# A change to a kernel

A Trainium2 kernel in raw Bass. Each change is traced through the code before it is run; then its result is given, and at the end why.

## The inputs

The reference program's inputs, by name, type and shape:

~~~text
L0_attn_x: float32 [2, 2048, 256]
L0_attn_Wq: float32 [2, 128, 256]
L0_attn_Wk: float32 [128, 256]
L0_attn_Wv: float32 [128, 256]
L0_attn_Wo: float32 [256, 256]
L0_ffn_Wg: float32 [256, 8]
L0_ffn_bg: float32 [8]
L0_ffn_Wt: float32 [256, 1]
L0_ffn_bt: float32 [1]
L0_ffn_W1: float32 [8, 256, 1024]
L0_ffn_b1: float32 [8, 1024]
L0_ffn_W2: float32 [8, 1024, 256]
L0_ffn_b2: float32 [8, 256]
L0_c: float32 [2, 256]
L0_wmod: float32 [256, 1536]
~~~

## The kernel

This version passes the check below. Parts that the changes do not touch are left out, as marked.

~~~python
from contextlib import ExitStack
import concourse.bass as bass
from concourse import mybir
F32 = mybir.dt.float32
F32R = mybir.dt.float32r
ALU = mybir.AluOpType
ACT = mybir.ActivationFunctionType
AX_X = mybir.AxisListType.X
P = 128
B, T, D = 2, 2048, 256
HS, NH = 128, 2
E, FF = 8, 1024
KD = D // P
NT = T // P
TILES = B * NT
FT = FF // P
UNIT = 4
UTOK = UNIT * P
UNITS = TILES // UNIT
QKV = (NH + 2) * HS
ROT = (NH + 1) * HS
SCALE = float(HS) ** -0.5
EPS = 1e-5
XS = 6
NG = E + 1
MAX_THRESHOLD = 0.125
def groups_of(t):
    return (t + 2) // 2
def blocks_of(t, g):
    return range(2 * g, min(2 * g + 2, t + 1))
def step_stages(s):
    ok = lambda t: 0 <= t < NT
    pv = []
    if ok(s - 1):
        n = groups_of(s - 1)
        pv = [("T", s - 1, 0)]
        for g in range(1, n):
            pv.append(("T", s - 1, g))
            pv.append(("PV", s - 1, g - 1))
        pv.append(("PV", s - 1, n - 1))
    half = max(3, (len(pv) // 4) * 2 + 1)
    stages = [("normT", s)] * (ok(s + 2) or ok(s - 3))
    stages += pv[:1]
    stages += [("O", s - 2)] * ok(s - 2)
    stages += [("scores", s, 0)] * ok(s)
    stages += pv[1:2]
    stages += [("softmax", s, 0)] * ok(s)
    stages += [("qkv", s + 1)] * ok(s + 1)
    stages += [("gate", s - 3)] * ok(s - 3)
    stages += [("hT", s + 2)] * ok(s + 2)
    stages += pv[2:half]
    stages += [("h2", s - 3)] * ok(s - 3)
    stages += [("rope", s + 1)] * ok(s + 1)
    stages += [("Y", s - 2)] * ok(s - 2)
    stages += [("norm", s)] * (ok(s + 3) or ok(s - 2))
    stages += [("scores", s, 1)] * ok(s)
    stages += pv[half:half + 4]
    stages += [("softmax", s, 1)] * ok(s)
    stages += [("rotT", s + 1)] * ok(s + 1)
    stages += pv[half + 4:]
    stages += [("xn", s)] * (ok(s + 3) or ok(s - 2))
    return [(*stage, 0)[:3] for stage in stages]
PLAN = [stage for s in range(-3, NT + 3) for stage in step_stages(s)]
def count_stages():
    at, total = {}, {}
    for kind, t, g in PLAN:
        total[kind] = total.get(kind, 0) + 1
        at[kind, t, g] = total[kind]
    return at, total
AT, TOTAL = count_stages()
def turns(kinds, banks):
    bank, before, last = {}, {}, [None] * banks
    for n, stage in enumerate(stage for stage in PLAN if stage[0] in kinds):
        bank[stage], before[stage] = n % banks, last[n % banks]
        last[n % banks] = stage
    return bank, before
T_BANK, T_BEFORE = turns(("T", "normT"), 2)
_, M_BEFORE = turns(("qkv", "Y", "rotT"), 1)
def adaln_block(nc, x, wqkvT, woT, wgt, bgt, w1, b1, w2, b2, c, wmod, cos, sin, ident, mask, lo_rows, out):
    xf = x.rearrange("b (t p) d -> p (b t) d", p=P)
    of = out.rearrange("b (t p) d -> p (b t) d", p=P)
    x1_dram = nc.dram_tensor("x1_scratch", [P, TILES, D], F32).ap()
    outer = ExitStack()
    with outer:
        def sem(name):
            return outer.enter_context(nc.semaphore(name))
        def psum(name, shape):
            return outer.enter_context(nc.psum_tensor(name, shape, F32))
        def keep(name, shape, dt=F32):
            return outer.enter_context(nc.sbuf_tensor(name, shape, dt))
        score_ps = psum("score_ps", [P, 4, 512])
        tr_ps = psum("tr_ps", [P, 2, 512])
        o_ps = psum("o_ps", [P, 512])
        m_ps = psum("m_ps", [P, 512])
        h2_hi = keep("h2_hi", [P, KD, TILES * P], F32R)
        h2_lo = keep("h2_lo", [P, KD, TILES * P], F32R)
        w1_raw = keep("w1_raw", [P, KD, FF])
        ident_sb = keep("ident_sb", [P, P])
        logits = keep("logits", [P, TILES, NG])
        gates = keep("gates", [P, TILES, E])
        gb_rows = keep("gb_rows", [P, B, D])
        b1_cols = keep("b1_cols", [P, E * FT])
        s_ld = [sem(f"s_ld{i}") for i in range(14)]
        (l_ident, l_c, l_wmod, l_wqkv, l_wo, l_cos, l_sin, l_mask, l_wgt, l_bgt, l_b1, l_w1, l_b2, l_lor) = s_ld
        s_x = [sem(f"s_x{i}") for i in range(XS)]
        s_st = [sem(f"s_st{i}") for i in range(2)]
        s_pre_e = sem("s_pre_e")
        s_pre_a = sem("s_pre_a")
        s_pre_d = sem("s_pre_d")
        s_pre_p = sem("s_pre_p")
        s_batch = sem("s_batch")
        pe_scores, pe_T, pe_PV = sem("pe_scores"), sem("pe_T"), sem("pe_PV")
        pe_qkv, pe_rotT, pe_Y, pe_gate = sem("pe_qkv"), sem("pe_rotT"), sem("pe_Y"), sem("pe_gate")
        pe_normT = sem("pe_normT")
        act_exp, act_T, act_O = sem("act_exp"), sem("act_T"), sem("act_O")
        act_hT, act_qkv, act_V = sem("act_hT"), sem("act_qkv"), sem("act_V")
        act_rot, act_h2, act_ln, act_rstd = sem("act_rot"), sem("act_h2"), sem("act_ln"), sem("act_rstd")
        dve_max, dve_negmax = sem("dve_max"), sem("dve_negmax")
        dve_T, dve_O, dve_rot = sem("dve_T"), sem("dve_O"), sem("dve_rot")
        dve_logits, act_hf = sem("dve_logits"), sem("act_hf")
        dve_recip, dve_y0, dve_x1 = sem("dve_recip"), sem("dve_y0"), sem("dve_x1")
        dve_stats, dve_norm = sem("dve_stats"), sem("dve_norm")
        pool_sin, dve_even = sem("pool_sin"), sem("dve_even")
        pool_cos, dve_odd = sem("pool_cos"), sem("dve_odd")
        pool_hT, pool_V, pool_h2 = sem("pool_hT"), sem("pool_V"), sem("pool_h2")
        pool_ln, dve_xn = sem("pool_ln"), sem("dve_xn")
        s_gate = sem("s_gate")
        s_gexp = sem("s_gexp")
        s_b2 = sem("s_b2")
        s_wst, s_wtr, s_wtc, s_init, s_acc = (sem("s_wst"), sem("s_wtr"), sem("s_wtc"),
                                              sem("s_init"), sem("s_acc"))
        s_first1, s_first2 = sem("s_first1"), sem("s_first2")
        l_w2 = sem("l_w2")
        split_chain, w_split = sem("split_chain"), sem("w_split")
        up_done, up_free, lo_done, h_free = sem("up_done"), sem("up_free"), sem("lo_done"), sem("h_free")
        g_done = sem("g_done")
        down_done, dve_first, dve_evict = sem("down_done"), sem("dve_first"), sem("dve_evict")
        act_evict, pool_first, pool_evict = sem("act_evict"), sem("pool_first"), sem("pool_evict")
        pool_scaled, pool_out = sem("pool_scaled"), sem("pool_out")
        l_x1 = [sem(f"l_x1_{i}") for i in range(2)]
        s_out = [sem(f"s_out{i}") for i in range(2)]
        def wait_alone(eng, *waits):
            waits = [(w, v if isinstance(v, int) else eng.to_reg(v)) for w, v in waits]
            eng.wait_ge(l_ident, 16)
            for w in waits:
                eng.wait_ge(*w)
        attention = ExitStack()
        with attention:
            def sb(name, shape, dt=F32):
                return attention.enter_context(nc.sbuf_tensor(name, shape, dt))
            k_hi, k_lo = sb("k_hi", [P, T], F32R), sb("k_lo", [P, T], F32R)
            v_hi, v_lo = sb("v_hi", [P, NT, HS], F32R), sb("v_lo", [P, NT, HS], F32R)
            probs = sb("probs", [P, 2, NH, T])
            wmod_raw = probs[:, 0, :, :].rearrange("p h t -> p (h t)")[:, 0:KD * 6 * D].rearrange(
                "p (k n) -> p k n", k=KD)
            wqkv_raw = probs[:, 1, 0, 0:KD * QKV].rearrange("p (k n) -> p k n", k=KD)
            s_rows = probs[:, 1, 1, 0:KD * B * P].rearrange("p (k b n) -> p k b n", k=KD, b=B)
            gates_raw = probs[:, 1, 1, 1024:2048].rearrange("p (b n) -> p b n", b=B)
            gates_abs = probs[:, 1, 0, 1024:2048].rearrange("p (b n) -> p b n", b=B)
            pT_hi, pT_lo = sb("pT_hi", [P, 2, 512], F32R), sb("pT_lo", [P, 2, 512], F32R)
            cos_sb, sin_sb = sb("cos_sb", [P, NT, HS // 2]), sb("sin_sb", [P, NT, HS // 2])
            wqkv_hi, wqkv_lo = sb("wqkv_hi", [P, KD, QKV], F32R), sb("wqkv_lo", [P, KD, QKV], F32R)
            wo_raw, wo_ga = sb("wo_raw", [P, NH, D]), sb("wo_ga", [P, NH, D])
            wo_hi, wo_lo = sb("wo_hi", [P, NH, D], F32R), sb("wo_lo", [P, NH, D], F32R)
            ga_rows = sb("ga_rows", [P, B, D])
            mask_raw, mask_r, ident_r = sb("mask_raw", [P, P]), sb("mask_r", [P, P], F32R), sb("ident_r", [P, P], F32R)
            wgt_sb = sb("wgt_sb", [P, KD, NG])
            c_cols = sb("c_cols", [P, KD, B])
            c_exp, c_sig, c_rec, s_cols = (sb(n, [P, KD, B]) for n in ("c_exp", "c_sig", "c_rec", "s_cols"))
            mod_cols = sb("mod_cols", [P, B, 4, KD])
            mod_b = sb("mod_b", [P, 4, KD])
            x_sb = sb("x_sb", [P, XS, D])
            x1_sb, y0_sb = sb("x1_sb", [P, 2, D]), sb("y0_sb", [P, D])
            xn = sb("xn", [P, 2, D])
            hf = sb("hf", [P, 2, KD, P])
            hT_hi, hT_lo = sb("hT_hi", [P, KD, P], F32R), sb("hT_lo", [P, KD, P], F32R)
            qkv = sb("qkv", [P, QKV])
            rot_c, rot_s, rot = sb("rot_c", [P, ROT]), sb("rot_s", [P, ROT]), sb("rot", [P, ROT])
            q_hi, q_lo = sb("q_hi", [P, 2, NH * P], F32R), sb("q_lo", [P, 2, NH * P], F32R)
            o_hi, o_lo = sb("o_hi", [P, NH * P], F32R), sb("o_lo", [P, NH * P], F32R)
            top, neg = sb("top", [P, 2]), sb("neg", [P, 2])
            sums, rsums = sb("sums", [P, 4, NH]), sb("rsums", [P, NH])
            stats, mv = sb("stats", [P, 2, 6]), sb("mv", [P, 2, 2])
            var_eps, ln_v, rs0, rs1, rs2, rs3, rstd = (sb(n, [P, 2]) for n in (
                "var_eps", "ln_v", "rs0", "rs1", "rs2", "rs3", "rstd"))
            ok = lambda t: 0 <= t < NT
            def done(sem_, b, kind, t, g=0, times=1, minus=0):
                return (sem_, b * (TOTAL[kind] * times) + AT[kind, t, g] * times - minus)
            def batch_end(eng, b):
                wait_alone(eng, (act_h2, b * NT + NT), (pool_h2, b * NT + NT), (dve_logits, b * NT + NT),
                           (s_st[0], b * (NT // 2 * 16) + NT // 2 * 16), (s_st[1], b * (NT // 2 * 16) + NT // 2 * 16))
            attention_block = ExitStack()
            block = attention_block.enter_context(nc.Block())
            @block.sync
            def _(sp):
                sp.dma_start(ident_sb[:], ident).then_inc(l_ident, 16)
                sp.dma_start(c_cols[:], c).then_inc(l_c, 16)
                sp.dma_start(wmod_raw, wmod.rearrange("(k p) n -> p k n", p=P)).then_inc(l_wmod, 16)
                sp.dma_start(wqkv_raw, wqkvT.rearrange("(k p) n -> p k n", p=P)).then_inc(l_wqkv, 16)
                sp.dma_start(wo_raw[:], woT.rearrange("(h p) n -> p h n", p=P)).then_inc(l_wo, 16)
                sp.dma_start(cos_sb[:], cos.rearrange("(t p) n -> p t n", p=P)).then_inc(l_cos, 16)
                sp.dma_start(sin_sb[:], sin.rearrange("(t p) n -> p t n", p=P)).then_inc(l_sin, 16)
                sp.dma_start(mask_raw[:], mask).then_inc(l_mask, 16)
                sp.dma_start(wgt_sb[:], wgt.rearrange("(k p) n -> p k n", p=P)).then_inc(l_wgt, 16)
                sp.dma_start(b1_cols[:], b1).then_inc(l_b1, 16)
                sp.dma_start(w1_raw[:], w1[0].rearrange("(k p) n -> p k n", p=P)).then_inc(l_w1, 16)
                with sp.Fori(0, B) as b:
                    for t in range(NT + XS):
                        if t >= XS:
                            sp.wait_ge(*done(dve_x1, b, "Y", t - XS))
                            sp.dma_start(x1_dram[:, bass.ds(b * NT + (t - XS), 1), :],
                                         x1_sb[:, (t - XS) % 2:(t - XS) % 2 + 1, :]).then_inc(s_st[t % 2], 16)
                        if t < NT:
                            sp.dma_start(x_sb[:, t % XS:t % XS + 1, :],
                                         xf[:, bass.ds(b * NT + t, 1), :]).then_inc(s_x[t % XS], 16)
                    batch_end(sp, b)
            def x_loaded(b, t):
                per = len(range(t % XS, NT, XS))
                return s_x[t % XS], b * (per * 16) + (t // XS + 1) * 16
            @block.tensor
            def _(pe):
                pe.wait_ge(l_wmod, 16)
                pe.wait_ge(s_pre_d, 4)
                for m, part in enumerate((1, 0, 4, 3)):
                    for j in range(KD):
                        for k in range(KD):
                            last = nc.tensor.matmul(m_ps[:, (m * KD + j) * B:(m * KD + j + 1) * B],
                                                    wmod_raw[:, k, part * D + j * P:part * D + (j + 1) * P],
                                                    s_cols[:, k, :], start=(k == 0), stop=(k == KD - 1))
                last.then_inc(s_pre_e, 1)
                for b in range(B):
                    for n, part in enumerate((2, 5)):
                        for k in range(KD):
                            last = nc.tensor.matmul(score_ps[:, b, n * D:(n + 1) * D], s_rows[:, k, b, :],
                                                    wmod_raw[:, k, part * D:(part + 1) * D],
                                                    start=(k == 0), stop=(k == KD - 1))
                last.then_inc(s_pre_e, 1)
                pe.wait_ge(s_pre_p, 2)
                pe.wait_ge(l_wgt, 16)
                def m_bank_free(b, stage):
                    was = M_BEFORE[stage]
                    if was:
                        reader = {"qkv": act_V, "Y": dve_x1, "rotT": dve_rot}[was[0]]
                        pe.wait_ge(*done(reader, b, *was))
                def t_bank_free(b, stage):
                    was = T_BEFORE[stage]
                    if was:
                        pe.wait_ge(*done(dve_T if was[0] == "T" else act_hf, b, *was))
                with pe.Fori(0, B) as b:
                    pe.wait_ge(s_batch, b * 4 + 4)
                    for stage in PLAN:
                        kind, t, g = stage
                        if kind == "scores":
                            if g == 0:
                                pe.wait_ge(*done(act_rot, b, "rotT", t, 0, 2))
                                pe.wait_ge(*done(dve_rot, b, "rotT", t))
                            if (t, g) != (0, 0):
                                pe.wait_ge(*done(act_exp, b, "softmax", *((t, 0) if g else (t - 1, 1))))
                            L = (t + 1) * P
                            q1, q2 = (q[:, t % 2, g * P:(g + 1) * P] for q in (q_hi, q_lo))
                            for c0 in range(0, L, 512):
                                w = min(512, L - c0)
                                o = score_ps[:, c0 // 512, 0:w]
                                diag = c0 + w == L
                                nc.tensor.matmul(o, q1, k_hi[:, c0:c0 + w], start=True, stop=False)
                                nc.tensor.matmul(o, q1, k_lo[:, c0:c0 + w], start=False, stop=False)
                                last = nc.tensor.matmul(o, q2, k_hi[:, c0:c0 + w], start=False, stop=not diag)
                                if diag:
                                    last = nc.tensor.matmul(score_ps[:, c0 // 512, w - P:w], ident_r[:],
                                                            mask_r[:], start=False, stop=True)
                            last.then_inc(pe_scores, 1)
                        elif kind == "T":
                            if g == 0:
                                pe.wait_ge(*done(act_exp, b, "softmax", t, 1))
                            t_bank_free(b, stage)
                            for j in blocks_of(t, g):
                                for h in range(NH):
                                    c0 = ((j % 2) * NH + h) * P
                                    last = nc.tensor.transpose(tr_ps[:, T_BANK[stage], c0:c0 + P],
                                                               probs[:, t % 2, h, j * P:(j + 1) * P], ident_sb[:])
                            last.then_inc(pe_T, 1)
                        elif kind == "PV":
                            slot = AT["T", t, g] % 2
                            pe.wait_ge(*done(dve_T, b, "T", t, g))
                            if g == 0:
                                if t > 0:
                                    pe.wait_ge(*done(dve_O, b, "O", t - 1))
                                if ok(t - 2):
                                    pe.wait_ge(*done(dve_logits, b, "gate", t - 2))
                                pe.wait_ge(*done(act_V, b, "qkv", t))
                                pe.wait_ge(*done(pool_V, b, "qkv", t))
                            o = o_ps[:, 0:NH * P]
                            for j in blocks_of(t, g):
                                r = slice((j % 2) * NH * P, (j % 2 + 1) * NH * P)
                                nc.tensor.matmul(o, v_hi[:, j, :], pT_hi[:, slot, r], start=(j == 0), stop=False)
                                nc.tensor.matmul(o, v_hi[:, j, :], pT_lo[:, slot, r], start=False, stop=False)
                                last = nc.tensor.matmul(o, v_lo[:, j, :], pT_hi[:, slot, r], start=False,
                                                        stop=(j == t))
                            last.then_inc(pe_PV, 1)
                        elif kind == "gate":
                            if ok(t + 1):
                                pe.wait_ge(*done(dve_O, b, "O", t + 1))
                            pe.wait_ge(*done(act_hf, b, "normT", t + 3))
                            for k in range(KD):
                                last = nc.tensor.matmul(o_ps[:, NH * P:NH * P + NG], hf[:, 1, k, :],
                                                        wgt_sb[:, k, :], start=(k == 0), stop=(k == KD - 1))
                            last.then_inc(pe_gate, 1)
                        elif kind == "qkv":
                            pe.wait_ge(*done(act_hT, b, "hT", t))
                            pe.wait_ge(*done(pool_hT, b, "hT", t))
                            m_bank_free(b, stage)
                            n = 0
                            for k in range(KD):
                                for a, w in ((hT_hi, wqkv_hi), (hT_hi, wqkv_lo), (hT_lo, wqkv_hi)):
                                    last = nc.tensor.matmul(m_ps[:], a[:, k, :], w[:, k, :], start=(n == 0),
                                                            stop=(n == 3 * KD - 1))
                                    n += 1
                            last.then_inc(pe_qkv, 1)
                        elif kind == "Y":
                            pe.wait_ge(*done(dve_O, b, "O", t))
                            m_bank_free(b, stage)
                            for h in range(NH):
                                for n, (a, w) in enumerate(((o_hi, wo_hi), (o_hi, wo_lo), (o_lo, wo_hi))):
                                    last = nc.tensor.matmul(m_ps[:, h * D:(h + 1) * D], a[:, h * P:(h + 1) * P],
                                                            w[:, h, :], start=(n == 0), stop=(n == 2))
                            last.then_inc(pe_Y, 1)
                        elif kind == "rotT":
                            pe.wait_ge(*done(dve_even, b, "rope", t))
                            pe.wait_ge(*done(dve_odd, b, "rope", t))
                            m_bank_free(b, stage)
                            for h in range(NH + 1):
                                last = nc.tensor.transpose(m_ps[:, h * P:(h + 1) * P], rot[:, h * P:(h + 1) * P],
                                                           ident_sb[:])
                            last.then_inc(pe_rotT, 1)
                        elif kind == "normT":
                            pe.wait_ge(*done(dve_xn, b, "xn", t - 1))
                            t_bank_free(b, stage)
                            for i, tile in enumerate((t + 2, t - 3)):
                                if ok(tile):
                                    for k in range(KD):
                                        c0 = (i * KD + k) * P
                                        last = nc.tensor.transpose(tr_ps[:, T_BANK[stage], c0:c0 + P],
                                                                   xn[:, i, k * P:(k + 1) * P], ident_sb[:])
                            last.then_inc(pe_normT, 1)
                    batch_end(pe, b)
            @block.scalar
            def _(act):
                act.preload_act_table_set("natural_log_exp_and_others")
                act.wait_ge(l_c, 16)
                nc.scalar.activation(c_exp[:], c_cols[:], ACT.Exp, scale=-1.0).then_inc(s_pre_a, 1)
                with act.Fori(0, B) as b:
                    for kind, t, g in PLAN:
                        if kind == "softmax":
                            act.wait_ge(*done(dve_negmax, b, "softmax", t, g))
                            if ok(t - 2):
                                act.wait_ge(*done(pe_PV, b, "PV", t - 2, groups_of(t - 2) - 1))
                            elif t == 0 and g == 0:
                                act.wait_ge(s_batch, b * 4 + 4)
                            L = (t + 1) * P
                            nc.scalar.activation(probs[:, t % 2, g, 0:L],
                                                 score_ps[:].rearrange("p c n -> p (c n)")[:, 0:L], ACT.Exp,
                                                 bias=neg[:, g:g + 1], scale=SCALE,
                                                 accum_out=sums[:, t % 4, g:g + 1]).then_inc(act_exp, 1)
                        elif kind == "T":
                            n = len(blocks_of(t, g)) * NH * P
                            slot = AT["T", t, g] % 2
                            act.wait_ge(*done(pe_T, b, "T", t, g))
                            before = AT["T", t, g] - 2
                            if before >= 1:
                                act.wait_ge(pe_PV, b * TOTAL["PV"] + before)
                            nc.scalar.activation(pT_hi[:, slot, 0:n], tr_ps[:, T_BANK[kind, t, g], 0:n],
                                                 ACT.Copy).then_inc(act_T, 1)
                        elif kind == "O":
                            act.wait_ge(*done(pe_PV, b, "PV", t, groups_of(t) - 1))
                            if t > 0:
                                act.wait_ge(*done(pe_Y, b, "Y", t - 1))
                            nc.scalar.activation(o_hi[:], o_ps[:, 0:NH * P], ACT.Copy).then_inc(act_O, 1)
                        elif kind == "hT":
                            act.wait_ge(*done(act_hf, b, "normT", t - 2))
                            if t > 0:
                                act.wait_ge(*done(pe_qkv, b, "qkv", t - 1))
                            nc.scalar.activation(hT_hi[:], hf[:, 0, :, :], ACT.Copy).then_inc(act_hT, 1)
                        elif kind == "qkv":
                            act.wait_ge(*done(pe_qkv, b, "qkv", t))
                            if t > 0:
                                act.wait_ge(*done(pool_cos, b, "rope", t - 1))
                                act.wait_ge(*done(pool_sin, b, "rope", t - 1))
                                act.wait_ge(*done(pool_V, b, "qkv", t - 1))
                            nc.scalar.activation(qkv[:], m_ps[:], ACT.Copy).then_inc(act_qkv, 1)
                            nc.scalar.activation(v_hi[:, t, :], m_ps[:, ROT:QKV], ACT.Copy).then_inc(act_V, 1)
                        elif kind == "norm":
                            act.wait_ge(*done(pool_ln, b, "norm", t, 0, 5, 4))
                            nc.scalar.activation(ln_v[:], var_eps[:], ACT.Ln).then_inc(act_ln, 1)
                            act.wait_ge(*done(act_ln, b, "norm", t))
                            nc.scalar.activation(rs0[:], ln_v[:], ACT.Exp, scale=-0.5).then_inc(act_rstd, 1)
                        elif kind == "rotT":
                            act.wait_ge(*done(pe_rotT, b, "rotT", t))
                            if ok(t - 2):
                                act.wait_ge(*done(pe_scores, b, "scores", t - 2, 1))
                            nc.scalar.activation(q_hi[:, t % 2, :], m_ps[:, 0:NH * P],
                                                 ACT.Copy).then_inc(act_rot, 1)
                            nc.scalar.activation(k_hi[:, t * P:(t + 1) * P], m_ps[:, NH * P:ROT],
                                                 ACT.Copy).then_inc(act_rot, 1)
                        elif kind == "normT":
                            act.wait_ge(*done(pe_normT, b, "normT", t))
                            if ok(t + 1):
                                act.wait_ge(*done(pool_hT, b, "hT", t + 1))
                            if ok(t - 4):
                                act.wait_ge(*done(pool_h2, b, "h2", t - 4))
                                act.wait_ge(*done(pe_gate, b, "gate", t - 4))
                            if t == -2:
                                act.wait_ge(s_batch, b * 4 + 4)
                            for i, tile in enumerate((t + 2, t - 3)):
                                if ok(tile):
                                    for k in range(KD):
                                        c0 = (i * KD + k) * P
                                        last = nc.scalar.activation(
                                            hf[:, i, k, :], tr_ps[:, T_BANK[kind, t, g], c0:c0 + P], ACT.Identity,
                                            scale=mod_b[:, 2 * i, k:k + 1], bias=mod_b[:, 2 * i + 1, k:k + 1])
                            last.then_inc(act_hf, 1)
                        elif kind == "h2":
                            wait_alone(act, done(act_hf, b, "normT", t + 3))
                            nc.scalar.activation(h2_hi[:, :, bass.ds(b * T + t * P, P)], hf[:, 1, :, :],
                                                 ACT.Copy).then_inc(act_h2, 1)
                    batch_end(act, b)
            @block.vector
            def _(dve):
                made = [0]
                def step(ins):
                    made[0] += 1
                    ins.then_inc(s_pre_d, 1)
                    dve.wait_ge(s_pre_d, made[0])
                dve.wait_ge(s_pre_a, 1)
                step(nc.vector.tensor_scalar_add(c_sig[:], c_exp[:], 1.0))
                step(nc.vector.reciprocal(c_rec[:], c_sig[:]))
                step(nc.vector.tensor_tensor(s_cols[:], c_cols[:], c_rec[:], ALU.mult))
                step(nc.vector.tensor_copy(s_rows, s_cols[:].unsqueeze(3).broadcast_to([P, KD, B, P])))
                dve.wait_ge(l_ident, 16)
                step(nc.vector.tensor_copy(ident_r[:], ident_sb[:]))
                dve.wait_ge(l_mask, 16)
                step(nc.vector.tensor_copy(mask_r[:], mask_raw[:]))
                step(nc.vector.memset(mv[:], 0.0))
                dve.wait_ge(s_pre_e, 1)
                step(nc.vector.tensor_copy(mod_cols[:].rearrange("p b m j -> p (m j) b"),
                                           m_ps[:, 0:4 * KD * B].rearrange("p (n b) -> p n b", b=B)))
                step(nc.vector.tensor_scalar_add(mod_cols[:, :, 0, :], mod_cols[:, :, 0, :], 1.0))
                step(nc.vector.tensor_scalar_add(mod_cols[:, :, 2, :], mod_cols[:, :, 2, :], 1.0))
# ... lines 448 to 457 left out
                with dve.Fori(0, B) as b:
# ... lines 459 to 468 left out
                    for kind, t, g in PLAN:
                        if kind == "softmax":
                            dve.wait_ge(*done(pe_scores, b, "scores", t, g))
                            L = (t + 1) * P
                            nc.vector.reduce_max(top[:, g:g + 1],
# ... lines 474 to 476 left out
                            nc.vector.tensor_scalar(neg[:, g:g + 1], top[:, g:g + 1], -SCALE, None,
                                                    ALU.mult).then_inc(dve_negmax, 1)
                        elif kind == "T":
                            n = len(blocks_of(t, g)) * NH * P
                            slot = AT["T", t, g] % 2
                            dve.wait_ge(*done(act_T, b, "T", t, g))
                            nc.vector.tensor_tensor(pT_lo[:, slot, 0:n], tr_ps[:, T_BANK[kind, t, g], 0:n],
                                                    pT_hi[:, slot, 0:n].bitcast(F32),
                                                    ALU.subtract).then_inc(dve_T, 1)
                        elif kind == "O":
                            dve.wait_ge(*done(act_O, b, "O", t))
                            nc.vector.tensor_tensor(o_lo[:], o_ps[:, 0:NH * P], o_hi[:].bitcast(F32),
                                                    ALU.subtract).then_inc(dve_O, 1)
                        elif kind == "gate":
                            dve.wait_ge(*done(pe_gate, b, "gate", t))
                            nc.vector.tensor_copy(logits[:, bass.ds(b * NT + t, 1), :],
                                                  o_ps[:, NH * P:NH * P + NG].unsqueeze(1)).then_inc(dve_logits, 1)
                        elif kind == "rope":
                            turned = lambda a, eo: a[:, 0:ROT].rearrange("p (h e i) -> p h e i", e=2,
                                                                         i=HS // 2)[:, :, eo, :]
# ... lines 497 to 502 left out
                            nc.vector.tensor_tensor(turned(rot, 1), turned(rot_c, 1), turned(rot_s, 0),
                                                    ALU.add).then_inc(dve_odd, 1)
                        elif kind == "rotT":
                            dve.wait_ge(*done(act_rot, b, "rotT", t, 0, 2))
                            nc.vector.tensor_tensor(q_lo[:, t % 2, :], m_ps[:, 0:NH * P],
                                                    q_hi[:, t % 2, :].bitcast(F32), ALU.subtract)
                            nc.vector.tensor_tensor(k_lo[:, t * P:(t + 1) * P], m_ps[:, NH * P:ROT],
                                                    k_hi[:, t * P:(t + 1) * P].bitcast(F32),
                                                    ALU.subtract).then_inc(dve_rot, 1)
                        elif kind == "Y":
                            if t > 0:
                                dve.wait_ge(*done(dve_x1, b, "Y", t - 1))
# ... lines 515 to 520 left out
                            if t >= 2:
                                dve.wait_ge(*done(dve_xn, b, "xn", t))
                                dve.wait_ge(s_st[t % 2], b * (NT // 2 * 16) + t // 2 * 16)
                            nc.vector.scalar_tensor_tensor(x1_sb[:, t % 2, :], m_ps[:, D:2 * D], rsums[:, 1:2],
                                                           y0_sb[:], ALU.mult, ALU.add).then_inc(dve_x1, 1)
                        elif kind == "norm":
                            s = t
                            if s > -3:
                                dve.wait_ge(*done(dve_xn, b, "xn", s - 1))
                            if ok(s + 3):
                                dve.wait_ge(*x_loaded(b, s + 3))
# ... lines 532 to 535 left out
                            last.then_inc(dve_stats, 1)
                            wait_alone(dve, done(dve_stats, b, "norm", s))
                            for i, tile in enumerate((s + 3, s - 2)):
                                if ok(tile):
                                    last = nc.vector.bn_aggr(mv[:, i, :], stats[:, i, :])
                            last.then_inc(dve_norm, 1)
                        elif kind == "xn":
                            dve.wait_ge(*done(pool_ln, b, "norm", t, 0, 5))
                            if t > -3:
                                dve.wait_ge(*done(pe_normT, b, "normT", t))
                            if ok(t + 3):
                                last = nc.vector.tensor_scalar(xn[:, 0, :], x_sb[:, (t + 3) % XS, :], mv[:, 0, 0:1],
                                                               rstd[:, 0:1], ALU.subtract, ALU.mult)
                            if ok(t - 2):
                                last = nc.vector.tensor_scalar(xn[:, 1, :], x1_sb[:, t % 2, :], mv[:, 1, 0:1],
                                                               rstd[:, 1:2], ALU.subtract, ALU.mult)
                            last.then_inc(dve_xn, 1)
                    batch_end(dve, b)
            @block.gpsimd
            def _(pool):
# ... lines 556 to 563 left out
                with pool.Fori(0, B) as b:
                    for kind, t, g in PLAN:
                        if kind == "hT":
                            pool.wait_ge(*done(act_hT, b, "hT", t))
                            nc.gpsimd.tensor_tensor(hT_lo[:], hf[:, 0, :, :], hT_hi[:].bitcast(F32),
                                                    ALU.subtract).then_inc(pool_hT, 1)
                        elif kind == "qkv":
                            pool.wait_ge(*done(act_V, b, "qkv", t))
                            nc.gpsimd.tensor_tensor(v_lo[:, t, :], qkv[:, ROT:QKV], v_hi[:, t, :].bitcast(F32),
                                                    ALU.subtract).then_inc(pool_V, 1)
                        elif kind == "rope":
                            half = lambda a: a[:, 0:ROT].rearrange("p (n i) -> p n i", i=HS // 2)
                            if t > 0:
                                pool.wait_ge(*done(dve_odd, b, "rope", t - 1))
                            for to, table, made in ((rot_c, cos_sb, pool_cos), (rot_s, sin_sb, pool_sin)):
                                nc.gpsimd.tensor_tensor(half(to), half(qkv),
                                                        table[:, t:t + 1, :].broadcast_to(
                                                            [P, 2 * (NH + 1), HS // 2]),
                                                        ALU.mult).then_inc(made, 1)
                        elif kind == "norm":
                            chain = lambda n: pool.wait_ge(*done(pool_ln, b, "norm", t, 0, 5, 5 - n))
                            chain_alone = lambda n: wait_alone(pool, done(pool_ln, b, "norm", t, 0, 5, 5 - n))
                            wait_alone(pool, done(dve_norm, b, "norm", t))
                            nc.gpsimd.tensor_scalar(var_eps[:], mv[:, :, 1], EPS, None, ALU.add).then_inc(pool_ln, 1)
                            pool.wait_ge(*done(act_rstd, b, "norm", t))
                            nc.gpsimd.tensor_tensor(rs1[:], rs0[:], rs0[:], ALU.mult).then_inc(pool_ln, 1)
                            chain(2)
# ... lines 591 to 594 left out
                            if t > -3:
                                pool.wait_ge(*done(dve_xn, b, "xn", t - 1))
                            nc.gpsimd.tensor_tensor(rstd[:], rs0[:], rs3[:], ALU.mult).then_inc(pool_ln, 1)
                        elif kind == "h2":
                            wait_alone(pool, done(act_h2, b, "h2", t))
                            tok = bass.ds(b * T + t * P, P)
                            nc.gpsimd.tensor_tensor(h2_lo[:, :, tok], hf[:, 1, :, :], h2_hi[:, :, tok].bitcast(F32),
# ... lines 602 to 605 left out
        with mixture:
            def mx(name, shape, dt=F32, ctx=mixture):
                return ctx.enter_context(nc.sbuf_tensor(name, shape, dt))
# ... lines 609 to 645 left out
                    def _(pool):
                        nc.gpsimd.memset(b2_raw[:], 0.0).then_inc(s_b2, 1)
                        pool.wait_ge(l_w2, 16)
                        nc.gpsimd.tensor_copy(w2_both[0][:, :, 0, :], w2_raw[:]).then_inc(s_first2, 1)
                        pool.wait_ge(s_first2, 1)
                        nc.gpsimd.tensor_tensor(w2_both[0][:, :, 1, :], w2_raw[:],
                                                w2_both[0][:, :, 0, :].bitcast(F32),
                                                ALU.subtract).then_inc(s_first2, 1)
                    @block.scalar
                    def _(act):
                        act.wait_ge(l_w1, 16)
                        nc.scalar.activation(w1_hi[0][:], w1_raw[:], ACT.Copy).then_inc(s_first1, 1)
                        act.wait_ge(s_gate, 3)
                        nc.scalar.activation(ge1[:], ge0[:], ACT.Exp).then_inc(s_gexp, 1)
                        nc.scalar.activation(gt[1][:], logits[:, :, E], ACT.Exp, scale=-1.0).then_inc(s_gexp, 1)
                        for q in range(UNITS):
                            act.wait_ge(s_wtr, q + 1)
                            if q:
                                act.wait_ge(s_init, q)
                            nc.scalar.activation(w_T[:], tr_ps[:, 0, 0:P], ACT.Copy).then_inc(s_wtc, 1)
# ... lines 666 to 668 left out
                        def step(ins):
                            made[0] += 1
                            ins.then_inc(s_gate, 1)
                            dve.wait_ge(s_gate, made[0])
# ... lines 673 to 736 left out
            def experts(eng, unit):
                def expert(e, par, last):
                    with eng.Fori(0, UNITS - 1) as t:
                        unit(e, par, t, (e, par, t + 1), last)
                    unit(e, par, UNITS - 1, None if last else (e + 1, 1 - par, 0), last)
                with eng.Fori(0, E // 2 - 1) as pair:
                    expert(pair * 2, 0, False)
                    expert(pair * 2 + 1, 1, False)
                expert(E - 2, 0, False)
                expert(E - 1, 1, True)
            def hidden(e, t, f):
                return e * (UNITS * FT) + t * FT + f
            AHEAD = 2
            def gate_of(e, t, j):
                return gates[:].rearrange("p t e -> p (t e)")[:, bass.ds(t * (UNIT * E) + (j * E + e), 1)]
            def wait_slot(eng, e, t, f):
                u = e * UNITS + t
                if f >= 4:
                    wait_alone(eng, (h_free, u * (FT - 1) + (f - 4) + 1 + 3))
                elif f == 3:
                    wait_alone(eng, (down_done, u * UNIT + 1))
                else:
                    wait_alone(eng, (h_free, u * (FT - 1) + f + 1))
            with nc.Block() as block:
# ... lines 761 to 781 left out
                def _(pe):
                    pe.sem_inc(h_free, 3)
                    pe.sem_inc(down_done, 1)
                    def up(e, par, t, f):
                        n = hidden(e, t, f)
                        pe.wait_ge(up_free, n + 1)
                        tok = bass.ds(t * UTOK, UTOK)
                        i = 0
                        for k in range(KD):
                            for w, h in ((w1_hi, h2_hi), (w1_hi, h2_lo), (w1_lo, h2_hi)):
                                last = nc.tensor.matmul(up_ps[f % 4], w[par][:, k, f * P:(f + 1) * P], h[:, k, tok],
                                                        start=(i == 0), stop=(i == 3 * KD - 1))
                                i += 1
                        last.then_inc(up_done, 1)
# ... lines 796 to 812 left out
                    def unit(e, par, t, following, last):
                        for f in range(FT):
                            if f + AHEAD < FT:
                                up(e, par, t, f + AHEAD)
                            elif following:
                                if following[1] != par and f + AHEAD == FT:
                                    pe.wait_ge(w_split, (e + 1) * (2 * UNITS))
                                up(*following, f + AHEAD - FT)
                            down(e, par, t, f)
# ... lines 822 to 828 left out
                    def gelu(e, par, t, f):
                        n = hidden(e, t, f)
                        wait_alone(act, (up_done, n + 1), (lo_done, n + 1))
                        bias = b1_cols[:, bass.ds(e * FT + f, 1)]
                        nc.scalar.activation(g_sb[:, f % 2, :], up_ps[f % 4], ACT.Gelu_apprx_tanh,
                                             bias=bias).then_inc(g_done, 1)
                        wait_slot(act, e, t, f)
                        nc.scalar.activation(h_hi[:, f % 4, :], up_ps[f % 4], ACT.Gelu_apprx_tanh,
                                             bias=bias).then_inc(up_free, 1)
                    def unit(e, par, t, following, last):
                        for f in range(AHEAD, FT):
                            gelu(e, par, t, f)
                        if following:
                            for f in range(AHEAD):
                                gelu(*following, f)
                        u = e * UNITS + t
                        for j in (2, 3):
                            wait_alone(act, (down_done, u * UNIT + j + 2), (pool_evict, 2 * u + j - 1))
                            nc.scalar.activation(y_sb[:, j - 2, :], down_ps[j], ACT.Copy,
                                                 scale=gate_of(e, t, j)).then_inc(act_evict, 1)
# ... lines 849 to 855 left out
                    def low(e, par, t, f):
                        n = hidden(e, t, f)
                        dve.wait_ge(g_done, n + 1)
                        dve.wait_ge(up_free, n + 4 + 1)
                        nc.vector.tensor_tensor(h_lo[:, f % 4, :], g_sb[:, f % 2, :], h_hi[:, f % 4, :].bitcast(F32),
                                                ALU.subtract).then_inc(lo_done, 1)
# ... lines 862 to 882 left out
                def _(pool):
                    pool.sem_inc(pool_evict, 2)
                    def add(e, t):
                        u = e * UNITS + t
                        tile = lambda j: acc[:, bass.ds(t * UNIT + j, 1), :]
                        for n, sem_, before in ((0, pool_first, act_evict), (1, pool_evict, pool_first)):
                            for j in (2, 3):
                                wait_alone(pool, (before, 2 * u + j - 1 + (2 if n == 0 else 0)))
                                nc.gpsimd.tensor_tensor(tile(j), tile(j),
                                                        y_sb[:, j - 2:j - 1, n * D:(n + 1) * D],
                                                        ALU.add).then_inc(sem_, 1)
# ... lines 894 to 907 left out
                    def expert(e, par):
                        wait_alone(pool, (down_done, e * (UNITS * UNIT) + 1), (l_w1, e * 16 + 32), (l_w2, e * 16 + 32))
                        with pool.Fori(0, UNITS) as t:
                            split(e, par, t)
                            add(e, t)
# ... lines 913 to 916 left out
                    for b in range(B):
                        with pool.Fori(0, UNITS // B // 2) as half:
                            for i in range(2):
                                t = half * 2 + (b * (UNITS // B) + i)
                                add(E - 1, t)
                                u = (E - 1) * UNITS + t
                                wait_alone(pool, (dve_evict, 2 * u + 2 + 2), (pool_evict, 2 * u + 2 + 2))
                                unit_acc = acc[:, bass.ds(t * UNIT, UNIT), :]
                                nc.gpsimd.tensor_tensor(unit_acc, unit_acc,
                                                        gb_rows[:, b:b + 1, :].broadcast_to([P, UNIT, D]),
                                                        ALU.mult).then_inc(pool_scaled, 1)
                                wait_alone(pool, (pool_scaled, t + 1), (l_x1[i], half * 16 + (b * (UNITS // B // 2) + 1) * 16))
                                nc.gpsimd.tensor_tensor(unit_acc, unit_acc, slabs[i],
                                                        ALU.add).then_inc(pool_out, 1)
def kernel(L0_attn_x, L0_attn_Wq, L0_attn_Wk, L0_attn_Wv, L0_attn_Wo, L0_ffn_Wg, L0_ffn_bg, L0_ffn_Wt, L0_ffn_bt,
# ... lines 932 to 935 left out
    A = np.asarray
# ... lines 937 to 963 left out
    args = [nc.dram_tensor(n, a.shape, mybir.dt.from_np(a.dtype), kind="ExternalInput").ap()
            for n, a in arrays.items()]
    args.append(nc.dram_tensor("out_dram", (B, T, D), F32, kind="ExternalOutput").ap())
# ... lines 967 to 970 left out
~~~

## The check

Each version is built for the chip and then run in the instruction-level simulator with its race detector on. The run must end, and the outputs must be finite and agree with the reference within bounds. A version can fail by a data race, a semaphore race, a deadlock, NaN or inf, wrong values, a read of memory that it has not written, or a refusal by the build. The simulator fills memory that was never written with NaN and refuses most reads of bytes that still belong to an earlier tile.

## Change 1, to the kernel above

~~~diff
--- before.py
+++ after.py
@@ -39,28 +39,29 @@
             pv.append(("PV", s - 1, g - 1))
         pv.append(("PV", s - 1, n - 1))
     half = max(3, (len(pv) // 4) * 2 + 1)
-    stages = [("normT", s)] * (ok(s + 2) or ok(s - 3))
-    stages += pv[:1]
+    stages = pv[:1]
+    stages += [("scores", s, 0)] * ok(s)
     stages += [("O", s - 2)] * ok(s - 2)
-    stages += [("scores", s, 0)] * ok(s)
+    stages += [("gate", s - 4)] * ok(s - 4)
     stages += pv[1:2]
     stages += [("softmax", s, 0)] * ok(s)
+    stages += [("Y", s - 2)] * ok(s - 2)
+    stages += pv[2:3]
     stages += [("qkv", s + 1)] * ok(s + 1)
-    stages += [("gate", s - 3)] * ok(s - 3)
-    stages += [("hT", s + 2)] * ok(s + 2)
-    stages += pv[2:half]
-    stages += [("h2", s - 3)] * ok(s - 3)
+    stages += [("norm", s)] * (ok(s + 3) or ok(s - 2))
+    stages += pv[3:half]
     stages += [("rope", s + 1)] * ok(s + 1)
-    stages += [("Y", s - 2)] * ok(s - 2)
-    stages += [("norm", s)] * (ok(s + 3) or ok(s - 2))
     stages += [("scores", s, 1)] * ok(s)
+    stages += [("normT", s)] * (ok(s + 2) or ok(s - 3))
     stages += pv[half:half + 4]
     stages += [("softmax", s, 1)] * ok(s)
+    stages += [("hT", s + 2)] * ok(s + 2)
+    stages += [("h2", s - 3)] * ok(s - 3)
+    stages += [("xn", s)] * (ok(s + 3) or ok(s - 2))
     stages += [("rotT", s + 1)] * ok(s + 1)
     stages += pv[half + 4:]
-    stages += [("xn", s)] * (ok(s + 3) or ok(s - 2))
     return [(*stage, 0)[:3] for stage in stages]
-PLAN = [stage for s in range(-3, NT + 3) for stage in step_stages(s)]
+PLAN = [stage for s in range(-3, NT + 4) for stage in step_stages(s)]
 def count_stages():
     at, total = {}, {}
     for kind, t, g in PLAN:
@@ -285,8 +286,8 @@
                             if g == 0:
                                 if t > 0:
                                     pe.wait_ge(*done(dve_O, b, "O", t - 1))
-                                if ok(t - 2):
-                                    pe.wait_ge(*done(dve_logits, b, "gate", t - 2))
+                                if ok(t - 3):
+                                    pe.wait_ge(*done(dve_logits, b, "gate", t - 3))
                                 pe.wait_ge(*done(act_V, b, "qkv", t))
                                 pe.wait_ge(*done(pool_V, b, "qkv", t))
                             o = o_ps[:, 0:NH * P]
@@ -298,8 +299,10 @@
                                                         stop=(j == t))
                             last.then_inc(pe_PV, 1)
                         elif kind == "gate":
-                            if ok(t + 1):
-                                pe.wait_ge(*done(dve_O, b, "O", t + 1))
+                            if ok(t + 2):
+                                pe.wait_ge(*done(dve_O, b, "O", t + 2))
+                            elif ok(t - 1):
+                                pe.wait_ge(*done(dve_logits, b, "gate", t - 1))
                             pe.wait_ge(*done(act_hf, b, "normT", t + 3))
                             for k in range(KD):
                                 last = nc.tensor.matmul(o_ps[:, NH * P:NH * P + NG], hf[:, 1, k, :],
~~~

### Trace

1. The diff, in order.
- `step_stages`: a step now runs T(s-1,0), scores(s,0), O(s-2), gate(s-4), pv[1:2], softmax(s,0), Y(s-2), pv[2:3], qkv(s+1), norm(s), pv[3:half], rope(s+1), scores(s,1), normT(s), pv[half:half+4], softmax(s,1), hT(s+2), h2(s-3), xn(s), rotT(s+1), the rest of pv.
- `PLAN` runs to s = NT+3. `AT`, `T_BANK`, `T_BEFORE` and `M_BEFORE` are recomputed (banks `tr_ps`, `m_ps`).
- PV at g 0 waits `dve_logits` for gate(t-3) (bank `o_ps`).
- gate(t) waits `dve_O` of t+2, else `dve_logits` of t-1.

2. Coverage of the slices. `half` is at least 3, so pv[:1], [1:2], [2:3], [3:half], [half:half+4], [half+4:] cover each element once. At s=1, pv is T(0,0), PV(0,0), and [2:3] is empty. At s=16, t=15 gives n=8 and 16 entries, half=9, still complete. Relative T/PV order is kept, so the act wait `pe_PV >= before` with `before = AT-2` names an earlier PV. At s=NT+3=19 only gate(15) survives: norm needs ok(22) or ok(17), and normT needs ok(21) or ok(16). TOTAL for gate is 16, and `batch_end` expects NT logits. Closed.

3. Does gate(s-4) read the right `hf[:, 1]`? normT(s-1) writes tile s-4 there, and gate waits `done(act_hf, b, "normT", t + 3)`, which is normT(s-1). The next writer is normT(s), later in step s; the act side waits `done(pe_gate, b, "gate", t - 4)`, gate(s-4), and `done(pool_h2, b, "h2", t - 4)`, from step s-1. First trip: gate(0) in step 4 reads normT(3)'s output, and normT(4) waits for it. Last: gate(15) in step 19, with normT(18) the last writer. In the next batch act's `batch_end` has waited for all logits, and those follow every `pe_gate`. Closed.

4. Is bank `o_ps` shared safely? Step 5: O(3) is read by act and then dve; gate(1) waits `dve_O` of t+2=3, and dve_O follows act_O, so both readers are off the bank. PV(4,0) then waits `dve_logits` of gate(t-3)=1, which stands before it in the plan, and `dve_O` of O(3). Gate's `start=True` clears the bits of the whole bank over its quadrants, as the Trainium skill's PSUM page says. All PV groups of tile 3 ended before O(3), and tile 4's come after gate(1), so no open sum is cut.

5. Can gate(t) overwrite columns 256:265 before gate(t-1) is copied? For t up to 13, PV(t+2,0) runs in step t+3 after gate(t-1) and waits logits(t-1) on PE; gate(t) comes later in step t+4. For t=0, PV(2,0) has no such wait and no prior gate exists. For t=14 and t=15 no such PV lies between, and `elif ok(t - 1)` waits logits 13 and 14. O(15) was waited for by gate(13). Act's O(s-2) against dve's logits copy: O waits the last PV of s-2, whose first PV waited logits(s-5), while the copy of gate(s-4) needs dve_O(s-2). No bank conflict.

6. Bank `m_ps`. The rotation is now Y(s-2), qkv(s+1), rotT(s+1). Middle trip s=5: Y(3) waits `dve_rot` for rotT(5); qkv(6) waits `dve_x1` for Y(3); rotT(6) waits `act_V` for qkv(6). Each is the last reader: act_V follows the `qkv` copy on act's strict FIFO, dve_rot comes after act_rot times 2, and dve_x1 follows the product through `y0_sb`. Early steps: qkv(0) in s=-1 has no predecessor, and rotT(0) waits qkv(0). The last, Y(15) in step 17, is behind `s_st` in `batch_end`. Closed by the generic `M_BEFORE`.

7. Bank `tr_ps` with normT moved between pv pieces. `turns` alternates over the new order, and `t_bank_free` picks `dve_T` or `act_hf` for the previous user of that bank. dve_T follows act_T through `done(act_T...)`. The pT slot uses `AT["T"] % 2`, independent of the bank. The PE wait always names an earlier stage. Closed.

8. `xn` and normT. PE normT(s) reads xn(s-1)'s output with `done(dve_xn, b, "xn", t - 1)`; dve xn(s) overwrites after `done(pe_normT, b, "normT", t)`, and normT(s) now stands before xn(s) in the same step. At s=-3 there is no normT and `if t > -3` skips the wait. At s=-2, xn(-3) exists. At s=18 normT waits xn(17), which exists since ok(15). Closed.

9. hT and `hT_hi`. hT(s+2) waits normT(s), earlier in the step, and `pe_qkv` for qkv(s+1), also earlier. qkv(s+1) waits hT(s+1) from step s-1. normT(s) overwrites `hf[:, 0]` after `pool_hT` of hT(s+1), from step s-1, and pool_hT follows act_hT. h2(s-3) waits normT(s) and precedes normT(s+1), which waits pool_h2. No cycle.

10. norm now sits before rope. Pool runs qkv(s+1), norm(s), rope(s+1): act_V has been waited on before rope reads `qkv`. Act's qkv(s+1) waits pool_cos, pool_sin and pool_V from step s-1. dve norm(s) needs xn(s-1); pool waits dve_norm and act_rstd; act waits the first `pool_ln`. Inside norm the chain is dve, pool, act, pool, with nothing forward. `rstd` is rewritten after xn(s-1). Lines 532 to 535 are left out, so the wait between Y's x1 write and the statistics is not visible; Y still precedes norm in the same step as before.

11. x and x1 slots. Y(t) in step t+2 waits xn(t) from step t and the store of t-2. That store is at sp iteration t+4, behind the load of t+3, which needs only Y(t-3). norm(s) needs load s+3, which needs Y(s-3) from step s-1. Reload of slot t%6 follows Y(t-6); before it norm(t-5) waited xn(t-6), so older reads are complete. Lines 515 to 520 are left out, but any wait of Y on softmax(t), Y(t) itself or x(t) points to this or an earlier stage.

12. scores, softmax, rotT. scores(s,0) needs softmax(s-1,1) and rotT(s), both in step s-1; scores(s,1) needs softmax(s,0), earlier in the step. softmax(s) waits the last PV of s-2, in step s-1, which frees `probs`. `sums` slot s%4 was read by Y(s-4) in step s-2, and negmax(s) follows that on dve. rotT(s+1) rewrites q slot (s+1)%2 after scores(s-1,1). rope(s+1) writes `rot` after rotT(s), whose dve stage lies behind pe_rotT. O(s-2) needs Y(s-3), in step s-1. Closed.

13. Batch wrap. Step 19 ends with the gate; every engine's `batch_end` waits for 16 logits, 16 h2 and all stores. These imply Y, O, PV, T and normT finished. Act's normT(-2) waits `s_batch`, and the preceding norm(-3) and norm(-2) touch no `mod_b`. In the batch loop each semaphore still has one incrementing engine, or DMAs separated by waits. Closed.

14. Weighing. All visible waits point to earlier plan stages or run forward inside one stage, so no cycle arises. The riskiest new access is the gate matmul into `o_ps`, one step later than before; `pe.wait_ge(*done(dve_O, b, "O", t + 2))`, its `elif`, and PV's wait on gate(t-3) close it, while `pe_gate` of t-4 guards `hf`. What remains is the left-out dve lines of rope, Y and norm. The forecast is a pass.

Verdict before the run: it passes the check (chance of passing: 91 in 100).

### Result

The version passed the check.

## Why change 1 passed

A near version failed with a data race:

~~~text
PsumBankConflict: PSUM bank conflict (core 0): PE WRITE(o_ps) and the earlier DVE READ(o_ps) both use PSUM bank 6, partitions 0-31, and nothing orders them: the earlier instruction is DVE instruction #395 and engine PE is only synchronized with DVE instructions through #394.
Prior Instruction I-5020 : DVE TensorCopy out=[dt.float32@logits_set:R[DVE_tmp_5025][[288, 128], [1, 9]]] in=[dt.float32@o_ps_set+256:[[512, 128], [1, 9]]]  update:S[dve_logits]++1
[cut]
~~~

From that version to this one:

~~~diff
--- before.py
+++ after.py
@@ -302,4 +302,6 @@
                             if ok(t + 2):
                                 pe.wait_ge(*done(dve_O, b, "O", t + 2))
+                            elif ok(t - 1):
+                                pe.wait_ge(*done(dve_logits, b, "gate", t - 1))
                             pe.wait_ge(*done(act_hf, b, "normT", t + 3))
                             for k in range(KD):
~~~

The weak point is the drain of the last gates into `o_ps`. PE writes gate(t) to the same columns that DVE's `tensor_copy` into `logits` reads for gate(t-1), so PE must know that the copy has finished. Up to t = 13 the PV wait on `("gate", t - 3)` covers this: PV(t+2, 0) stands between the two gates and waits for logits(t-1). For t = 14 and t = 15 there is no later PV, and `ok(t + 2)` is false, so the first branch waits for nothing.

The added `elif ok(t - 1)` waits for logits(13) and logits(14). `done(act_hf, b, "normT", t + 3)` cannot replace it for gate(15). There it names normT(18), whose PE stage waits for xn(17), and that precedes the copy of gate(14) in the DVE stream; no later wait on the way names that copy. For gate(14) it names normT(17), which follows norm(17) on act. That stage waits through `pool_ln` and `dve_norm` for a DVE instruction behind the copy of gate(13), so this pair is already ordered indirectly.

The near version lacks just this branch. Its message names a PE write of `o_ps` against the DVE `TensorCopy` from `o_ps_set+256`, nine columns wide, which updates `dve_logits`: the logits copy. PE was synchronized only through #394 and the copy is #395. The tile is not printed; likely the pair is copy(14) and gate(15), since normT(18) had waited for `dve_xn` of xn(17), the DVE stage just before that copy.

The deciding rule comes from the message and the Trainium skill's PSUM page: two engines on one bank and quadrant must be ordered.

The trace in hindsight. The forecast was right. Step 5 decided it: it found that gates 14 and 15 have no PV between them and their predecessors, and closed both with the `elif`. The near run's message shows that this branch is needed. Steps 10 and 11 leaned on left-out DVE lines of norm and Y. The pass settles those doubts for the simulator's check only, and it settles nothing about the chip. Step 13's claim of one incrementing engine for each semaphore also reaches into left-out lines, such as those that raise `s_batch`; the printed code does not prove it.

To carry over. When a pipeline stage is delayed and its bank's reuse was protected by waits in another stage, check the drain trips where that other stage no longer runs, and find the wait there that names the bank's last reader.
